# A change to a kernel

A Trainium2 kernel in Tile for eight cores. Each change is traced through the code before it is run; then its result is given, and at the end why.

## The inputs

From the reference program:

~~~python
kernel_name = 'mk_flamingo_gated_d1_seqx_r4_356e8e'
~~~

The reference program's inputs, by name, type and shape, before any split over the cores:

~~~text
x: bfloat16 [8, 256, 512]
ctx_2048: bfloat16 [8, 256, 512]
g_xattn: bfloat16 [1]
g_ffn: bfloat16 [1]
L0_xattn_theta_w: bfloat16 [128, 256]
L0_xattn_theta_b: bfloat16 [128]
L0_xattn_phi_w: bfloat16 [128, 256]
L0_xattn_phi_b: bfloat16 [128]
L0_xattn_g_w: bfloat16 [128, 256]
L0_xattn_g_b: bfloat16 [128]
L0_xattn_ln_gamma: bfloat16 [128, 512]
L0_xattn_ln_beta: bfloat16 [128, 512]
L0_xattn_out_w: bfloat16 [256, 128]
L0_xattn_out_b: bfloat16 [256]
L0_ffn_Wg: bfloat16 [8, 512, 512]
L0_ffn_Wu: bfloat16 [8, 512, 512]
L0_ffn_Wd: bfloat16 [8, 512, 512]
L0_ffn_Wr: bfloat16 [512, 8]
L0_ffn_temperature: bfloat16 [1]
~~~

## The kernel

This version passes the check below.

~~~python
from concourse import mybir
import concourse.bass as bass
from concourse.kernels.custom_comms.operand import DstId, remote_transfer
from concourse.libnrt import (
    TRN2_NUM_CORES_PER_NODE as NODE,
    PhysicalAddress,
    get_dma_mask_from_physical,
    logical_to_physical_core_id,
)
from concourse.masks import make_identity
F32 = mybir.dt.float32
BF = mybir.dt.bfloat16
ALU = mybir.AluOpType
ACT = mybir.ActivationFunctionType
AX = mybir.AxisListType
ENG = mybir.EngineType
CORES = ("core_a", "core_b", "hbm")
LOWER = 0.21231792754821915
CENTER = 0.36787944117144233
def input_shard_spec():
    return {"x": (CORES, None, None), "ctx_2048": (CORES, None, None)}
def kernel(tc, ins, outs):
    nc = tc.nc
    out = outs[0]
    V, S, G, T = nc.vector, nc.scalar, nc.gpsimd, nc.tensor
    HALF = [slice(0, 256), slice(256, 512)]
    with (
        tc.tile_pool(name="cst", bufs=1) as cst,
        tc.tile_pool(name="wk", bufs=2) as wk,
        tc.tile_pool(name="sm", bufs=1) as sm,
        tc.tile_pool(name="ps", bufs=6, space=bass.MemoryType.PSUM) as pp,
        tc.tile_pool(name="psy", bufs=1, space=bass.MemoryType.PSUM) as py,
    ):
        def bank(shape, dt=F32, nm="bk"):
            return pp.tile(shape, dt, name=nm, tag="p")
        def const(shape, dt, nm):
            return cst.tile(shape, dt, name=nm)
        ms = tc.manual_schedule(engines={ENG.PE, ENG.Activation, ENG.DVE, ENG.SP, ENG.Pool})
        ms.__enter__()
        xt = const([128, 2, 512], BF, "xt")
        ct = const([128, 2, 512], BF, "ct")
        xr = ins["x"][0].rearrange("(c p) t -> p c t", p=128)
        cr = ins["ctx_2048"][0].rearrange("(c p) t -> p c t", p=128)
        thw = const([128, 256], BF, "thw")
        phw = const([128, 256], BF, "phw")
        gw = const([128, 256], BF, "gw")
        oww = const([128, 2, 128], BF, "oww")
        gam = const([128, 512], BF, "gam")
        bet = const([128, 512], BF, "bet")
        wr = const([128, 4, 8], BF, "wr")
        bias = const([128, 4], BF, "bias")
        gbrow = const([1, 128], BF, "gbrow")
        gsc = const([128, 3], BF, "gsc")
        S.preload_act_table_set("natural_log_exp_and_others")
        nc.sync.dma_start(out=xt[:, 0, :], in_=xr[:, 0, :])
        nc.scalar.dma_start(out=xt[:, 1, :], in_=xr[:, 1, :])
        nc.sync.dma_start(out=phw[:], in_=ins["L0_xattn_phi_w"][:, :])
        nc.scalar.dma_start(out=thw[:], in_=ins["L0_xattn_theta_w"][:, :])
        nc.sync.dma_start(out=ct[:], in_=cr)
        nc.scalar.dma_start(out=bias[:, 0:1], in_=ins["L0_xattn_theta_b"][:].unsqueeze(1))
        nc.scalar.dma_start(out=bias[:, 1:2], in_=ins["L0_xattn_phi_b"][:].unsqueeze(1))
        nc.sync.dma_start(out=gw[:], in_=ins["L0_xattn_g_w"][:, :])
        nc.sync.dma_start(out=gbrow[:], in_=ins["L0_xattn_g_b"][:].unsqueeze(0))
        nc.sync.dma_start(out=gsc[:, 0:1], in_=ins["g_xattn"][:].unsqueeze(0).to_broadcast([128, 1]))
        nc.sync.dma_start(out=oww[:], in_=ins["L0_xattn_out_w"][:, :].rearrange("(c p) l -> p c l", p=128))
        nc.sync.dma_start(out=bet[:], in_=ins["L0_xattn_ln_beta"][:, :])
        nc.sync.dma_start(out=gam[:], in_=ins["L0_xattn_ln_gamma"][:, :])
        nc.sync.dma_start(out=wr[:], in_=ins["L0_ffn_Wr"][:, :].rearrange("(k p) e -> p k e", p=128))
        onesb = const([128, 128], BF, "onesb")
        V.memset(onesb[:], 1.0)
        eps = const([128, 1], F32, "eps")
        V.memset(eps[:], 1e-5)
        ones = const([128, 128], F32, "ones")
        V.memset(ones[:], 1.0 / 65536.0)
        cen = const([128, 1], F32, "cen")
        V.memset(cen[:], 0.5 - CENTER)
        ident = const([128, 128], BF, "ident")
        make_identity(nc, ident[:])
        bf32 = const([128, 4], F32, "bf32")
        tg = const([128, 2], F32, "tg")
        te = const([128, 3], F32, "te")
        one = const([128, 1], F32, "one")
        V.memset(one[:], 1.0)
        G.dma_start(out=gsc[:, 1:2], in_=ins["g_ffn"][:].unsqueeze(0).to_broadcast([128, 1]))
        G.dma_start(out=gsc[:, 2:3], in_=ins["L0_ffn_temperature"][:].unsqueeze(0).to_broadcast([128, 1]))
        G.dma_start(out=bias[:, 2:4], in_=ins["L0_xattn_out_b"][:].rearrange("(c p) -> p c", p=128))
        G.tensor_copy(bf32[:, 0:2], bias[:, 0:2])
        W = {}
        for e in range(8):
            for k in ("Wg", "Wu", "Wd"):
                t = const([128, 4, 512], BF, f"{k}{e}")
                nc.sync.dma_start(out=t[:], in_=ins["L0_ffn_" + k][e].rearrange("(c p) f -> p c f", p=128))
                W[k, e] = t
        def warm(n):
            wp = bank([128, 4, 128])
            for _ in range(n):
                T.matmul(wp[:], lhsT=onesb[:], rhs=onesb[:].unsqueeze(1).to_broadcast([128, 4, 128]),
                         start=True, stop=True)
        def stat_tiles(nm):
            return [sm.tile([128, 2, w], F32, name=nm + k) for w, k in ((12, "s"), (2, "m"), (1, "l"), (1, "r"))]
        def rstd(L, c):
            S.activation(L[2][:, c, :], L[1][:, c, 1:2], ACT.Ln, bias=eps[:])
            S.activation(L[3][:, c, :], L[2][:, c, :], ACT.Exp, scale=-0.5)
        def wtrans(src):
            ps = bank([128, 2, 128], BF)
            for c in range(2):
                T.transpose(ps[:, c, :], src(c), ident[:])
            return ps
        xn = const([128, 2, 512], BF, "xn")
        thT, phT, gT, oT = (const([128, 2, 128], BF, n) for n in ("thT", "phT", "gT", "oT"))
        L1 = stat_tiles("l1")
        warm(6)
        ph_p = wtrans(lambda c: phw[:, c * 128:(c + 1) * 128])
        th_p = wtrans(lambda c: thw[:, c * 128:(c + 1) * 128])
        warm(2)
        for c in range(2):
            V.bn_stats(out=L1[0][:, c, 0:6], in_=xt[:, c, :])
            V.bn_aggr(out=L1[1][:, c, :], in_=L1[0][:, c, 0:6])
        rstd(L1, 0)
        S.copy(phT[:], ph_p[:])
        rstd(L1, 1)
        def norm_x(c):
            V.tensor_scalar(out=xn[:, c, :], in0=xt[:, c, :], scalar1=L1[1][:, c, 0:1], scalar2=L1[3][:, c, :],
                            op0=ALU.subtract, op1=ALU.mult)
        norm_x(0)
        V.tensor_copy(thT[:], th_p[:])
        norm_x(1)
        ph, th = (const([128, 512], BF, n) for n in ("ph", "th"))
        thp, php = ([bank([128, 256]) for _ in range(2)] for _ in range(2))
        def theta(q):
            for c in range(2):
                T.matmul(thp[q][:], lhsT=thT[:, c, :], rhs=ct[:, c, HALF[q]], start=(c == 0), stop=(c == 1))
        theta(0)
        for c in range(2):
            for q in range(2):
                T.matmul(php[q][:], lhsT=phT[:, c, :], rhs=xn[:, c, HALF[q]], start=(c == 0), stop=(c == 1))
        theta(1)
        g_p = wtrans(lambda c: gw[:, c * 128:(c + 1) * 128])
        for dst, src, b, q in ((th, thp, 0, 0), (ph, php, 1, 0), (ph, php, 1, 1), (th, thp, 0, 1)):
            if b == q:
                S.activation(dst[:, HALF[q]], src[q][:], ACT.Identity, bias=bf32[:, b:b + 1])
            else:
                V.tensor_scalar(out=dst[:, HALF[q]], in0=src[q][:], scalar1=bf32[:, b:b + 1], scalar2=None,
                                op0=ALU.add)
        S.copy(gT[:], g_p[:])
        nmb = sm.tile([128, 4], BF, name="nmb")
        sp, sc, pT, tx = ([None] * 4 for _ in range(4))
        rb = sm.tile([128, 4], F32, name="rb")
        tn = const([128, 4, 128], F32, "tn")
        tst = sm.tile([128, 4, 2], F32, name="tst")
        tsq = const([128, 4, 128], F32, "tsq")
        tsl = [slice(i * 128, (i + 1) * 128) for i in range(4)]
        def score(i):
            sp[i] = py.tile([128, 512], F32, name="y0") if i == 2 else bank([128, 512])
            T.matmul(sp[i][:], lhsT=th[:, tsl[i]], rhs=ph[:], start=True, stop=True)
        def rowmax(i):
            V.tensor_reduce(out=nmb[:, i:i + 1], in_=sp[i][:], axis=AX.X, op=ALU.max, negate=True)
        def scoreT(i):
            sc[i] = bank([128, 4, 128])
            for j in range(4):
                T.matmul(sc[i][:, j, :], lhsT=ph[:, tsl[j]], rhs=th[:, tsl[i]], start=(j == 0), stop=False)
        def shift(i):
            T.matmul(sc[i][:], lhsT=nmb[:, i:i + 1].to_broadcast([128, 128]),
                     rhs=ident[:].unsqueeze(1).to_broadcast([128, 4, 128]), start=False, stop=True)
        def expo(i):
            pT[i] = wk.tile([128, 4, 128], BF, name="pT", bufs=4)
            S.activation(pT[i][:], sc[i][:], ACT.Exp)
        def apply(i):
            tx[i] = bank([128, 130])
            for j in range(4):
                T.matmul(tx[i][:, 0:129], lhsT=pT[i][:, j, :], rhs=gs[:, j, 0:129], start=(j == 0), stop=(j == 3))
        def recip(i):
            V.reciprocal(rb[:, i:i + 1], tx[i][:, 128:129])
        def norm(i):
            if i != 2:
                V.tensor_scalar(out=tn[:, i, :], in0=tx[i][:, 0:128], scalar1=rb[:, i:i + 1], scalar2=0.0,
                                op0=ALU.mult, op1=ALU.add, accum_out=tst[:, i, 0:1])
            else:
                S.activation(tn[:, i, :], tx[i][:, 0:128], ACT.Copy, scale=rb[:, i:i + 1], accum_out=tst[:, i, 0:1])
        def square(i):
            if i == 3:
                S.activation(tsq[:, i, :], tx[i][:, 0:128], ACT.Square, scale=rb[:, i:i + 1],
                             accum_out=tst[:, i, 1:2])
            else:
                V.scalar_tensor_tensor(out=tsq[:, i, :], in0=tn[:, i, :], scalar=1.0, in1=tn[:, i, :], op0=ALU.mult,
                                       op1=ALU.mult, accum_out=tst[:, i, 1:2])
        R = lambda n, sh=[128, 2, 8]: sm.tile(sh, F32, name=n)
        hit = R("hit", [128, 1])
        gs = const([128, 4, 130], BF, "gs")
        V.memset(gs[:, :, 128:130], 1.0)
        gp = py.tile([128, 4, 128], F32, name="y1")
        T.matmul(gp[:], lhsT=onesb[0:1, :], rhs=gbrow[:].unsqueeze(1).to_broadcast([1, 4, 128]),
                 start=True, stop=True)
        def project(js):
            for j in js:
                for c in range(2):
                    T.matmul(gp[:, j, :], lhsT=xn[:, c, tsl[j]], rhs=gT[:, c, :], start=False, stop=(c == 1),
                             skip_group_check=True)
        def weigh(i):
            shift(i)
            expo(i)
        for i in range(2):
            score(i)
            rowmax(i)
        o_p = wtrans(lambda c: oww[:, c, :])
        S.activation(te[:, 0:1], gsc[:, 0:1], ACT.Exp, scale=2.0)
        S.activation(te[:, 1:2], te[:, 0:1], ACT.Ln, bias=one[:])
        S.copy(oT[:], o_p[:])
        S.activation(te[:, 2:3], te[:, 1:2], ACT.Exp, scale=-1.0)
        S.activation(tg[:, 0:1], te[:, 2:3], ACT.Identity, scale=-2.0, bias=one[:])
        scoreT(0)
        project(range(4))
        S.copy(gs[:, :, 0:128], gp[:])
        score(2)
        rowmax(2)
        weigh(0)
        scoreT(1)
        score(3)
        rowmax(3)
        weigh(1)
        scoreT(2)
        weigh(2)
        apply(0)
        scoreT(3)
        weigh(3)
        recip(0)
        norm(0)
        square(0)
        apply(1)
        apply(2)
        recip(1)
        norm(1)
        recip(2)
        square(1)
        norm(2)
        apply(3)
        recip(3)
        square(3)
        square(2)
        norm(3)
        V.tensor_scalar(out=hit[:], in0=gsc[:, 2:3], scalar1=2.0, scalar2=None, op0=ALU.mult)
        V.reciprocal(hit[:], hit[:])
        gb_p = [bank([128, 4, 128], BF) for _ in range(2)]
        for i, src in enumerate((gam, bet)):
            for j in range(4):
                T.transpose(gb_p[i][:, j, :], src[:, tsl[j]], ident[:])
        gamT = const([128, 4, 128], BF, "gamT")
        nbeT = const([128, 4, 128], BF, "nbeT")
        tgi = const([128, 2, 128], BF, "tgi")
        own = const([128, 2, 128], BF, "own")
        sc32 = const([128, 1, 128], F32, "sc32")
        G.tensor_scalar(out=sc32[:, 0, :], in0=ident[:], scalar1=tg[:, 0:1], scalar2=None, op0=ALU.mult)
        G.tensor_copy(tgi[:, 0, :], sc32[:, 0, :])
        G.tensor_tensor(out=tgi[:, 1, :], in0=sc32[:, 0, :], in1=tgi[:, 0, :], op=ALU.subtract)
        G.tensor_scalar(out=own[:], in0=oT[:], scalar1=tg[:, 0:1], scalar2=None, op0=ALU.mult)
        wrt = const([128, 3, 4, 8], BF, "wrt")
        wr32 = const([128, 4, 8], F32, "wr32")
        G.tensor_scalar(out=wrt[:, 0], in0=wr[:], scalar1=-1.0, scalar2=None, op0=ALU.mult)
        G.tensor_scalar(out=wr32[:], in0=wr[:], scalar1=tg[:, 0:1], scalar2=None, op0=ALU.mult)
        G.tensor_copy(wrt[:, 1], wr32[:])
        G.tensor_tensor(out=wrt[:, 2], in0=wr32[:], in1=wrt[:, 1], op=ALU.subtract)
        S.copy(gamT[:], gb_p[0][:])
        S.activation(nbeT[:], gb_p[1][:], ACT.Copy, scale=-1.0)
        y = [py.tile([128, 512], F32, name=f"y{c}") for c in range(2)]
        ysb = const([128, 2, 512], F32, "ysb")
        w32 = sm.tile([128, 2, 8], F32, name="w32")
        obias = const([128, 2], F32, "obias")
        G.tensor_scalar(out=obias[:], in0=bias[:, 2:4], scalar1=tg[:, 0:1], scalar2=None, op0=ALU.mult)
        def base(c, lo, hi):
            mms = [(ident[:], xt[:, c, :])]
            mms += [(tgi[:, 0, :], ct[:, c, :]), (own[:, c, :], bet[:]), (tgi[:, 1, :], ct[:, c, :])]
            for i in range(lo, hi):
                T.matmul(y[c][:], lhsT=mms[i][0], rhs=mms[i][1], start=(i == 0), stop=(i == 3))
        mm = sm.tile([128, 2], F32, name="mm")
        nv = sm.tile([128, 3], F32, name="nv")
        base(0, 0, 2)
        mep = bank([128, 4, 2])
        T.matmul(mep[:], lhsT=ones[:], rhs=tst[:], start=True, stop=True)
        base(0, 2, 4)
        base(1, 0, 4)
        V.tensor_reduce(out=mm[:], in_=mep[:].rearrange("p i k -> p k i"), axis=AX.X, op=ALU.add)
        V.scalar_tensor_tensor(out=nv[:, 0:1], in0=mm[:, 0:1], scalar=mm[:, 0:1], in1=mm[:, 1:2],
                               op0=ALU.mult, op1=ALU.subtract)
        S.activation(nv[:, 1:2], nv[:, 0:1], ACT.Ln, scale=-1.0, bias=eps[:])
        S.activation(nv[:, 2:3], nv[:, 1:2], ACT.Exp, scale=-0.5)
        w1 = const([128, 4, 128], F32, "w1")
        hn = const([128, 4, 128], BF, "hn")
        h = const([128, 512], BF, "h")
        V.scalar_tensor_tensor(out=w1[:], in0=tn[:], scalar=mm[:, 0:1], in1=gamT[:], op0=ALU.subtract, op1=ALU.mult)
        for q in range(2):
            js = slice(2 * q, 2 * q + 2)
            V.scalar_tensor_tensor(out=hn[:, js, :], in0=w1[:, js, :], scalar=nv[:, 2:3], in1=nbeT[:, js, :],
                                   op0=ALU.mult, op1=ALU.max)
        xcT = const([128, 2, 4, 256], BF, "xcT")
        xc_p = [bank([128, 4, 256], BF) for _ in range(2)]
        def turn(i, c):
            for k in range(4):
                T.transpose(xc_p[i][:, k, c * 128:(c + 1) * 128], (xt, ct)[i][:, c, tsl[k]], ident[:])
        for q in range(2):
            turn(0, q)
            hp = bank([128, 2, 128], BF)
            for j in range(2):
                T.transpose(hp[:, j, :], hn[:, 2 * q + j, :], ident[:])
            V.tensor_copy(h[:, HALF[q]], hp[:])
        S.copy(xcT[:, 0], xc_p[0][:])
        turn(1, 0)
        hw = bank([128, 8])
        for i, (src, w) in enumerate(((hn, wr), (nbeT, wrt[:, 0]))):
            for k in range(4):
                T.matmul(hw[:], lhsT=src[:, k, :], rhs=w[:, k, :], start=(i == 0 and k == 0), stop=(i == 1 and k == 3))
        hw2 = const([128, 2, 8], BF, "hw2")
        S.copy(hw2[:, 0, :], hw[:])
        V.tensor_tensor(out=hw2[:, 1, :], in0=hw[:], in1=hw2[:, 0, :], op=ALU.subtract)
        L2 = stat_tiles("l2")
        mv2, rs2 = L2[1], L2[3]
        for c in range(2):
            for q in range(2):
                T.matmul(y[c][:, HALF[q]], lhsT=own[:, c, :], rhs=h[:, HALF[q]], start=False, stop=True,
                         skip_group_check=True)
        turn(1, 1)
        S.copy(xcT[:, 1], xc_p[1][:])
        sw_p = bank([128, 8])
        for k in range(4):
            T.matmul(sw_p[:], lhsT=onesb[:], rhs=wr[:, k, :], start=(k == 0), stop=(k == 3))
        sw = sm.tile([128, 8], F32, name="sw")
        lp = bank([128, 2, 8])
        for c in range(2):
            mms = [(xcT[:, 0, k, c * 128:(c + 1) * 128], wr[:, k, :]) for k in range(4)]
            mms += [(own[:, c, :], hw2[:, p, :]) for p in range(2)]
            mms += [(xcT[:, 1, k, c * 128:(c + 1) * 128], wrt[:, p, k, :]) for k in range(4) for p in (1, 2)]
            for i, (a, b) in enumerate(mms):
                T.matmul(lp[:, c, :], lhsT=a, rhs=b, start=(i == 0), stop=(i == len(mms) - 1))
        warm(2)
        xb = const([128, 2, 512], BF, "xb")
        xT = const([128, 4, 256], BF, "xT")
        for c in range(2):
            V.bn_stats(out=L2[0][:, c, 0:6], in_=y[c][:])
            if c == 0:
                V.bn_aggr(out=mv2[:, c, :], in_=L2[0][:, c, 0:6])
                rstd(L2, c)
        def norm_y(c, sl=slice(0, 512)):
            V.tensor_scalar(out=xb[:, c, sl], in0=y[c][:, sl], scalar1=mv2[:, c, 0:1], scalar2=rs2[:, c, :],
                            op0=ALU.subtract, op1=ALU.mult)
        def transpose_x(src, c, dst, eng):
            xp = bank([128, 4, 128], BF)
            for k in range(4):
                T.transpose(xp[:, k, :], src[:, c, tsl[k]], ident[:])
            eng(dst[:, :, c * 128:(c + 1) * 128], xp[:])
        for k in range(4):
            norm_y(0, tsl[k])
            if k == 0:
                V.bn_aggr(out=mv2[:, 1, :], in_=L2[0][:, 1, 0:6])
                rstd(L2, 1)
        def quarter(k):
            xp = bank([128, 128], BF)
            T.transpose(xp[:], xb[:, 0, tsl[k]], ident[:])
            S.copy(xT[:, k, 0:128], xp[:])
        for k in range(3):
            quarter(k)
        norm_y(1)
        hts = {}
        pending = []
        def flush(keep=0):
            while len(pending) > keep:
                pending.pop(0)()
        def gate_up(e, t0, n, side=None):
            ts = slice(t0, t0 + n)
            nf = 512 // n
            hr = wk.tile([128, 4, n], BF, name=f"hr{n}", bufs=7 if n == 128 else 4)
            hts[e, t0] = hr
            for f2 in range(4 // nf):
                g = bank([128, nf, n])
                uu = bank([128, nf, n])
                for dst, w in ((g, W["Wg", e]), (uu, W["Wu", e])):
                    for q in range(nf):
                        f = f2 * nf + q
                        for k in range(4):
                            T.matmul(dst[:, q, :], lhsT=w[:, k, f * 128:(f + 1) * 128], rhs=xT[:, k, ts],
                                     start=(k == 0), stop=(k == 3))
                        if side is not None and dst is uu and q == nf // 2 - 1:
                            next(side, None)
                    flush()
                    if side is not None:
                        next(side, None)
                    flush()
                def evac(g=g, uu=uu, f2=f2):
                    sg = wk.tile([128, nf, n], BF, name=f"sg{n}", bufs=3)
                    S.activation(sg[:], g[:], ACT.Silu)
                    V.tensor_tensor(out=hr[:, f2 * nf:(f2 + 1) * nf, :], in0=sg[:], in1=uu[:], op=ALU.mult)
                pending.append(evac)
        def first_gate_up(side):
            hr = wk.tile([128, 4, 128], BF, name="hr128", bufs=7)
            hts[0, 0] = hr
            g, uu = bank([128, 4, 128]), bank([128, 4, 128])
            for k in range(4):
                if k == 1:
                    quarter(3)
                    S.preload_act_table_set("silu_and_others")
                if k == 3:
                    next(side, None)
                for dst, w in ((g, W["Wg", 0]), (uu, W["Wu", 0])):
                    for f in range(4):
                        T.matmul(dst[:, f, :], lhsT=w[:, k, tsl[f]], rhs=xT[:, k, 0:128], start=(f == 0 and k == 0),
                                 stop=(k == 3), skip_group_check=f > 0)
            def evac():
                sg = wk.tile([128, 4, 128], BF, name="sg128", bufs=3)
                S.activation(sg[:], g[:], ACT.Silu)
                V.tensor_tensor(out=hr[:], in0=sg[:], in1=uu[:], op=ALU.mult)
            pending.append(evac)
        def add_in(dp, e, c, sl, to=None):
            V.scalar_tensor_tensor(out=ysb[:, c, sl] if to is None else to, in0=dp, scalar=w32[:, c, e:e + 1],
                                   in1=ysb[:, c, sl], op0=ALU.mult, op1=ALU.add)
        def down(e, t0, n, to=None, alt=0, cs=None):
            ht = hts[e, t0]
            for c in cs or range(t0 // 128, (t0 + n) // 128):
                dp = py.tile([128, 512], F32, name=f"y{c ^ alt}")
                for f in range(4):
                    T.matmul(dp[:], lhsT=ht[:, f, c * 128 - t0:(c + 1) * 128 - t0], rhs=W["Wd", e][:, f, :],
                             start=(f == 0), stop=(f == 3))
                pending.append(lambda dp=dp, c=c: add_in(dp[:], e, c, slice(0, 512), to))
        def router():
            th2, z, z2, dist, wz, fm, wt, m8 = [R(n) for n in ("th2", "z", "z2", "dist", "wz", "fm", "wt", "m8")]
            ab = R("ab", [128, 2, 2, 8])
            s1, ne = R("s1", [128, 2]), R("ne", [128, 2])
            bc = lambda a: a[:].unsqueeze(2).to_broadcast([128, 2, 8])
            transpose_x(xb, 1, xT, V.tensor_copy)
            yield
            lg, rh = R("lg"), R("rh", [128, 2, 1])
            V.tensor_copy(sw[:], sw_p[:])
            V.tensor_scalar(out=rh[:], in0=rs2[:], scalar1=hit[:], scalar2=None, op0=ALU.mult)
            for c in range(2):
                V.scalar_tensor_tensor(out=lg[:, c, :], in0=sw[:], scalar=mv2[:, c, 0:1], in1=lp[:, c, :],
                                       op0=ALU.mult, op1=ALU.subtract, reverse1=True)
                S.activation(th2[:, c, :], lg[:, c, :], ACT.Tanh, scale=rh[:, c, :])
            yield
            S.activation(dist[:], th2[:], ACT.Abs, scale=0.5, bias=cen[:])
            S.activation(ab[:, 0], dist[:], ACT.Tanh, scale=5.0)
            S.activation(ab[:, 1], dist[:], ACT.Tanh, scale=0.5 / 0.3)
            S.activation(tg[:, 1:2], gsc[:, 1:2], ACT.Tanh)
            V.tensor_scalar(out=z[:], in0=th2[:], scalar1=2.0 * LOWER - 1.0, scalar2=None, op0=ALU.is_ge)
            V.scalar_tensor_tensor(out=z2[:], in0=th2[:], scalar=0.0, in1=z[:], op0=ALU.is_le, op1=ALU.mult)
            V.tensor_scalar(out=ab[:], in0=ab[:], scalar1=1.0, scalar2=None, op0=ALU.add)
            V.reciprocal(ab[:], ab[:])
            V.tensor_scalar(out=ab[:], in0=ab[:], scalar1=2.0, scalar2=-1.0, op0=ALU.mult, op1=ALU.add)
            yield
            for c in range(2):
                V.max(out=m8[:, c, :], in_=ab[:, 1, c, :])
            V.tensor_tensor(out=wz[:], in0=ab[:, 0], in1=z2[:], op=ALU.mult)
            V.memset(m8[:, :, 2:8], -1.0)
            V.tensor_reduce(out=s1[:], in_=wz[:], axis=AX.X, op=ALU.add)
            for c in range(2):
                V.match_replace(out=fm[:, c, :], in_to_replace=m8[:, c, :], in_values=ab[:, 1, c, :], imm_value=0.0)
            V.tensor_scalar(out=ne[:], in0=s1[:], scalar1=1e-8, scalar2=None, op0=ALU.is_lt)
            V.tensor_tensor(out=fm[:], in0=ab[:, 1], in1=fm[:], op=ALU.subtract)
            V.tensor_tensor(out=fm[:], in0=fm[:], in1=bc(ne), op=ALU.mult)
            yield
            V.tensor_tensor(out=wt[:], in0=fm[:], in1=wz[:], op=ALU.add)
            V.tensor_reduce(out=s1[:], in_=wt[:], axis=AX.X, op=ALU.add)
            V.tensor_scalar(out=s1[:], in0=s1[:], scalar1=1e-8, scalar2=None, op0=ALU.max)
            V.reciprocal(s1[:], s1[:])
            V.tensor_scalar(out=s1[:], in0=s1[:], scalar1=tg[:, 1:2], scalar2=None, op0=ALU.mult)
            V.tensor_tensor(out=w32[:], in0=wt[:], in1=bc(s1), op=ALU.mult)
            yield
            S.activation(ysb[:, 0, :], y[0][:], ACT.Identity, bias=obias[:, 0:1])
            yield
            S.activation(ysb[:, 1, :], y[1][:], ACT.Identity, bias=obias[:, 1:2])
        steps = [(0, 0, 128), (0, 128, 128)] + [(e, 0, 256) for e in range(1, 5)] + [(e, 0, 128) for e in (5, 6, 7)]
        fin = [(e, 128, 128) for e in (5, 6, 7)]
        AHEAD = 4
        PIECES = [(0, slice(0, 512)), (1, HALF[0]), (1, HALF[1])]
        ob = [const([128, p[1].stop - p[1].start], BF, f"ob{i}") for i, p in enumerate(PIECES)]
        every = [[const([128, 4, p[1].stop - p[1].start], BF, f"every{i}{k}") for k in range(2)]
                 for i, p in enumerate(PIECES)]
        r = router()
        first_gate_up(r)
        for s in steps[1:AHEAD]:
            gate_up(*s, side=r)
        for _ in r:
            pass
        main = len(steps) - AHEAD
        for i, s in enumerate(steps[:main]):
            down(*s)
            gate_up(*steps[i + AHEAD])
        down(*steps[main], cs=[0])
        gate_up(*fin[0])
        for i, s in enumerate(steps[main + 1:]):
            down(*s, alt=(i + 1) % 2, to=ob[0][:] if i == 2 else None)
            flush(1)
        gate_up(*fin[1])
        gate_up(*fin[2])
        def down_half(i, q):
            e = 4 + i
            ht = hts[4, 0][:, :, 128:256] if i == 0 else hts[e, 128]
            dp = bank([128, 256])
            for f in range(4):
                T.matmul(dp[:], lhsT=ht[:, f, :], rhs=W["Wd", e][:, f, HALF[q]], start=(f == 0), stop=(f == 3))
            pending.append(lambda: add_in(dp[:], e, 1, HALF[q], ob[1 + q][:] if i == 3 else None))
        for k, iq in enumerate(((0, 0), (1, 0), (0, 1), (2, 0), (3, 0), (1, 1), (2, 1), (3, 1))):
            down_half(*iq)
            flush(k == 0)
        ms.__exit__(None, None, None)
        with tc.collective(replica_groups=[list(range(8))], shared_outs=[t[:] for p in every for t in p], sems=6) as cc:
            for arm in tc.SwitchCoreId([ENG.Pool], n=256):
                rank = arm.logical % 8
                phys = lambda r: logical_to_physical_core_id(
                    (arm.logical - rank + r) % NODE, arm.node_id_4 & 1, trn_type="TRN2")
                dst = phys(0)
                pa = PhysicalAddress.from_phys(dst)
                mask = lambda r: get_dma_mask_from_physical(phys(r), dst)
                if rank == 0:
                    cc.wait_entry_barrier(synchronizes=[every[0][0][:]])
                for i in range(3):
                    if rank:
                        cc.remote_dma_fused([remote_transfer(
                            dst_ids=[DstId(rid=pa.rid, pnc=pa.pnc)], dma_engine_mask=mask(rank),
                            remote_sem=cc.sems[2 * i + rank // 4].sem, src=ob[i][:],
                            dst=every[i][rank // 4][:, rank % 4, :])])
                    else:
                        for k in range(2):
                            cc.wait_inc(cc.sems[2 * i + k],
                                        sum(bin(mask(r)).count("1") for r in range(max(1, 4 * k), 4 * k + 4)),
                                        acquire=[every[i][k][:]])
        pid = nc.sync.partition_id()
        with tc.If(pid == 0):
            for i, (c, sl) in enumerate(PIECES):
                rows = out[:, c * 128:(c + 1) * 128, sl].rearrange("r p t -> p r t")
                nc.sync.dma_start(out=rows[:, 0, :], in_=ob[i][:])
                nc.sync.dma_start(out=rows[:, 1:4, :], in_=every[i][0][:, 1:4, :])
                nc.sync.dma_start(out=rows[:, 4:8, :], in_=every[i][1][:])
~~~

## The check

Each version is built for the chip and then run in the instruction-level simulator with its race detector on. The run must end, and the outputs must be finite and agree with the reference within bounds. A version can fail by a data race, a semaphore race, a deadlock, NaN or inf, wrong values, a read of memory that it has not written, or a refusal by the build. The simulator fills memory that was never written with NaN and refuses most reads of bytes that still belong to an earlier tile. Tile gives a tile its slot at its first write; tiles of one tag take their slots in the order in which the code first writes them, while other ready work may be reordered; a deadlock over slots is found when the kernel is built.

## Change 1, to the kernel above

~~~diff
--- before.py
+++ after.py
@@ -271,12 +271,21 @@
             mms += [(tgi[:, 0, :], ct[:, c, :]), (own[:, c, :], bet[:]), (tgi[:, 1, :], ct[:, c, :])]
             for i in range(lo, hi):
                 T.matmul(y[c][:], lhsT=mms[i][0], rhs=mms[i][1], start=(i == 0), stop=(i == 3))
+        xcT = const([128, 2, 4, 256], BF, "xcT")
+        xc_p = [bank([128, 4, 256], BF)] + [None] * 2
+        def turn(i, c):
+            for k in range(4):
+                dst = xc_p[1 + c][:, k, :] if i else xc_p[0][:, k, c * 128:(c + 1) * 128]
+                T.transpose(dst, (xt, ct)[i][:, c, tsl[k]], ident[:])
         mm = sm.tile([128, 2], F32, name="mm")
         nv = sm.tile([128, 3], F32, name="nv")
         base(0, 0, 2)
         mep = bank([128, 4, 2])
         T.matmul(mep[:], lhsT=ones[:], rhs=tst[:], start=True, stop=True)
         base(0, 2, 4)
+        turn(0, 0)
+        turn(0, 1)
+        S.copy(xcT[:, 0], xc_p[0][:])
         base(1, 0, 4)
         V.tensor_reduce(out=mm[:], in_=mep[:].rearrange("p i k -> p k i"), axis=AX.X, op=ALU.add)
         V.scalar_tensor_tensor(out=nv[:, 0:1], in0=mm[:, 0:1], scalar=mm[:, 0:1], in1=mm[:, 1:2],
@@ -291,38 +300,45 @@
             js = slice(2 * q, 2 * q + 2)
             V.scalar_tensor_tensor(out=hn[:, js, :], in0=w1[:, js, :], scalar=nv[:, 2:3], in1=nbeT[:, js, :],
                                    op0=ALU.mult, op1=ALU.max)
-        xcT = const([128, 2, 4, 256], BF, "xcT")
-        xc_p = [bank([128, 4, 256], BF) for _ in range(2)]
-        def turn(i, c):
-            for k in range(4):
-                T.transpose(xc_p[i][:, k, c * 128:(c + 1) * 128], (xt, ct)[i][:, c, tsl[k]], ident[:])
+        hw = bank([128, 8])
+        hw2 = const([128, 2, 8], BF, "hw2")
+        def through(src, w, ks, start=False, stop=False):
+            for k in ks:
+                T.matmul(hw[:], lhsT=src[:, k, :], rhs=w[:, k, :], start=start and k == ks[0], stop=stop and k == ks[-1])
         for q in range(2):
-            turn(0, q)
             hp = bank([128, 2, 128], BF)
             for j in range(2):
                 T.transpose(hp[:, j, :], hn[:, 2 * q + j, :], ident[:])
             V.tensor_copy(h[:, HALF[q]], hp[:])
-        S.copy(xcT[:, 0], xc_p[0][:])
-        turn(1, 0)
-        hw = bank([128, 8])
-        for i, (src, w) in enumerate(((hn, wr), (nbeT, wrt[:, 0]))):
-            for k in range(4):
-                T.matmul(hw[:], lhsT=src[:, k, :], rhs=w[:, k, :], start=(i == 0 and k == 0), stop=(i == 1 and k == 3))
-        hw2 = const([128, 2, 8], BF, "hw2")
-        S.copy(hw2[:, 0, :], hw[:])
-        V.tensor_tensor(out=hw2[:, 1, :], in0=hw[:], in1=hw2[:, 0, :], op=ALU.subtract)
+            if q == 0:
+                through(nbeT, wrt[:, 0], range(4), start=True)
+        through(hn, wr, range(4), stop=True)
         L2 = stat_tiles("l2")
         mv2, rs2 = L2[1], L2[3]
+        def ctx_part(c):
+            xc_p[1 + c] = bank([128, 4, 128], BF)
+            turn(1, c)
+            S.copy(xcT[:, 1, :, c * 128:(c + 1) * 128], xc_p[1 + c][:])
+        ctx_part(0)
         for c in range(2):
             for q in range(2):
                 T.matmul(y[c][:, HALF[q]], lhsT=own[:, c, :], rhs=h[:, HALF[q]], start=False, stop=True,
                          skip_group_check=True)
-        turn(1, 1)
-        S.copy(xcT[:, 1], xc_p[1][:])
+        ctx_part(1)
         sw_p = bank([128, 8])
         for k in range(4):
             T.matmul(sw_p[:], lhsT=onesb[:], rhs=wr[:, k, :], start=(k == 0), stop=(k == 3))
         sw = sm.tile([128, 8], F32, name="sw")
+        xb = const([128, 2, 512], BF, "xb")
+        xT = const([128, 4, 256], BF, "xT")
+        for c in range(2):
+            V.bn_stats(out=L2[0][:, c, 0:6], in_=y[c][:])
+            if c == 0:
+                V.tensor_copy(hw2[:, 0, :], hw[:])
+                V.bn_aggr(out=mv2[:, c, :], in_=L2[0][:, c, 0:6])
+                V.tensor_tensor(out=hw2[:, 1, :], in0=hw[:], in1=hw2[:, 0, :], op=ALU.subtract)
+                rstd(L2, c)
+        warm(3)
         lp = bank([128, 2, 8])
         for c in range(2):
             mms = [(xcT[:, 0, k, c * 128:(c + 1) * 128], wr[:, k, :]) for k in range(4)]
@@ -330,14 +346,6 @@
             mms += [(xcT[:, 1, k, c * 128:(c + 1) * 128], wrt[:, p, k, :]) for k in range(4) for p in (1, 2)]
             for i, (a, b) in enumerate(mms):
                 T.matmul(lp[:, c, :], lhsT=a, rhs=b, start=(i == 0), stop=(i == len(mms) - 1))
-        warm(2)
-        xb = const([128, 2, 512], BF, "xb")
-        xT = const([128, 4, 256], BF, "xT")
-        for c in range(2):
-            V.bn_stats(out=L2[0][:, c, 0:6], in_=y[c][:])
-            if c == 0:
-                V.bn_aggr(out=mv2[:, c, :], in_=L2[0][:, c, 0:6])
-                rstd(L2, c)
         def norm_y(c, sl=slice(0, 512)):
             V.tensor_scalar(out=xb[:, c, sl], in0=y[c][:, sl], scalar1=mv2[:, c, 0:1], scalar2=rs2[:, c, :],
                             op0=ALU.subtract, op1=ALU.mult)
@@ -396,7 +404,7 @@
                 if k == 1:
                     quarter(3)
                     S.preload_act_table_set("silu_and_others")
-                if k == 3:
+                if k == 2:
                     next(side, None)
                 for dst, w in ((g, W["Wg", 0]), (uu, W["Wu", 0])):
                     for f in range(4):
~~~

### Trace

1. The hunks, in order.
   - Hunk 1 moves `xcT` and `turn` up. `xc_p` becomes `[bank([128, 4, 256], BF)] + [None] * 2` (tag "p"). `turn(0, 0)`, `turn(0, 1)` and `S.copy(xcT[:, 0], xc_p[0][:])` now sit between `base(0, 2, 4)` and `base(1, 0, 4)`.
   - Hunk 2 creates `hw` before the `hp` loop and splits its eight matmuls into two `through` calls, nbeT first. It replaces the second [128,4,256] bank with two [128,4,128] banks in `ctx_part`, and moves the `xb`, `xT` and `bn_stats` block above `lp`. The `hw2` high half goes to VectorE, and `warm(3)` precedes `lp`.
   - Hunk 3 deletes the old `warm(2)` and the old statistics block.
   - Hunk 4 moves the first `next(side, None)` from `k == 3` to `k == 2`.

2. Indices of `turn`. For i=0 the destination is `xc_p[0][:, k, c * 128:(c + 1) * 128]`: k=0, c=0 gives columns 0-127, and k=3, c=1 gives columns 128-255 of row 3. The tile is 4 x 256 x 2 = 2048 bytes, exactly one bank. For i=1 the destination is `xc_p[1 + c][:, k, :]`, 128 wide in a 1024-byte tile. Is the `None` ever indexed? `xc_p[1 + c] = bank([128, 4, 128], BF)` stands directly before `turn(1, c)`, which closes it. Every transpose writes an even, contiguous 128-element run starting on a 4-byte boundary, so the pair-writing rule for 2-byte transposes does no harm.

3. Coverage of `xcT`. `S.copy(xcT[:, 0], xc_p[0][:])` follows both `turn(0, ...)` calls, so all 4 x 256 elements are written. `S.copy(xcT[:, 1, :, c * 128:(c + 1) * 128], xc_p[1 + c][:])` fills columns 0-127 for c=0 and 128-255 for c=1. The `lp` matmuls read `xcT[:, 0, k, ...]` and `xcT[:, 1, k, ...]` later in program order. No byte is read unwritten.

4. Does splitting `hw` keep the sum? First call: `through(nbeT, wrt[:, 0], range(4), start=True)`. At k=0 `start and k == ks[0]` is true; at k=1..3 it is false; stop is false throughout. Then hp for q=1 is transposed. Then `through(hn, wr, range(4), stop=True)` has start false for all k, and stop at k=3. The sum is nbeT·(−wr) + hn·wr, the former sum in another order. The Trainium skill's PSUM page says that a 2-byte transpose clears bits in its own bank, so the question is whether hp can share `hw`'s bank between the calls. `hw` is live until its VectorE reads, and a PSUM tile is padded to one bank, so the second hp has another slot. The partial sum survives. nbeT was written by `S.activation(nbeT[:], ...)` and `wrt[:, 0]` by GpSimd earlier.

5. `hw2` on VectorE. `V.tensor_copy(hw2[:, 0, :], hw[:])` reads one PSUM operand and writes SBUF bf16. `V.tensor_tensor(... in0=hw[:], in1=hw2[:, 0, :] ...)` has one PSUM and one SBUF input, which keeps to the limit of one PSUM tensor input. Both are issued before the `lp` matmuls that read `hw2[:, p, :]`. The same-engine read after write is an ordinary tile dependency that receives its semaphore.

6. Could the VectorE order make a cycle? VectorE issues `bn_stats` on y[0], the hw2 copy, `bn_aggr`, the subtraction, then `bn_stats` on y[1]. The first waits for the own·h matmuls into y[0], which stand on TensorE before `sw_p` and `lp`. `lp` waits for hw2. TensorE's earlier work needs `hn` and the `h` copies, placed earlier on VectorE, and the `xc_p` slots. ScalarE's two ctx copies wait for transposes only. All arrows point backward in program order.

7. ScalarE around the early copy. `S.copy(xcT[:, 0], ...)` now precedes the two `nv` activations. It waits for `turn(0, 1)`, which stands behind `base(0, 2, 4)` on TensorE. That needs tgi, own and bet; those come from GpSimd and DMA work that waits on earlier ScalarE results (`tg`, `oT`), not on nv. `mep` waits on `tst`, complete after `norm(3)`. There is no loop.

8. PSUM slots, six for tag "p", by first write: gb0, gb1, mep, xc0, hp0, hw, hp1, xc1, xc2, sw_p, wp, lp, q0, q1, q2, g, uu, q3, xp, then g' of the next step. A strict rotation would hand sw_p's slot to g. But in the passing order sw_p, lp, wp, q0, q1, q2, g, g is likewise the sixth after sw_p, while sw_p is read only in `router`. The allocator therefore takes a free slot, as the language describes.
   - Counted live at each first write: gb0 and gb1 are freed by the ScalarE copies; mep and xc0 make 2, and both end before hp0.
   - hw with hp1 is 2; hw with xc1 is 2; hw, xc2 at most 3 with an undrained neighbour; hw and sw_p are 2.
   - hw is released by the subtraction, before wp. Then sw_p and wp, sw_p and lp, and each quarter makes 3.
   - g and uu with sw_p and lp make 4, q3 makes 5, and xp makes at most 6 while q3 drains.
   - g' comes with sw_p, lp, g and uu: 5. Then `flush()` runs the first evacuation before the next router step, which reads sw_p and lp.

   No first write needs a slot whose last reader is issued later.

9. `next(side, None)` at `k == 2`. The first router step transposes `xb[:, 1]`, written by `norm_y(1)` before `first_gate_up`, and copies to `xT[:, :, 128:256]`. The matmuls read `xT[:, k, 0:128]`, so the bytes differ. `quarter(3)` at k=1 still precedes k=3. The open groups g and uu hold their own banks, so the transposes leave their bits alone. The number of router steps is unchanged, so the later yields fall where they did.

10. y groups and `lp`. `base(0, ...)` and `base(1, ...)` keep their start and stop flags, with transposes to other banks between. The own·h matmuls still use start=False on y[c], and both statistics blocks follow them. `bn_aggr` for c=1 remains at k==0 of the `norm_y` loop, after the moved `bn_stats`. `warm(3)` writes a tile that nobody reads, as the earlier warm calls do.

11. Weighing. No unordered access, missing writer, illegal operand or slot cycle was found. The riskiest new access is the second half of the `hw` accumulation across an intervening transpose, closed by `hw` remaining a live one-bank tile until `V.tensor_tensor(out=hw2[:, 1, :], ...)`. Next is the slot pressure at xp, closed by the live count in step 8. The forecast is a pass.

Verdict before the run: it passes the check (chance of passing: 88 in 100).

### Result

The version passed the check.

## Why change 1 passed

A near version read memory that it had not written, or went out of bounds:

~~~text
concourse.bass_interp.WorkerFailure: Worker process crashed during simulation: 1 (exit code 1), 2 (exit code 1), 3 (exit code 1), 4 (exit code 1), 5 (exit code 1), 6 (exit code 1), 7 (exit code 1), 8 (exit code 1)
Worker 1 raised RuntimeError: Attempt to read data for sbuf tensor hw2_439 (id: 89) accessed memory that's uninitialized
(The other workers' errors are in this exception's `raised`, and on stderr.)
~~~

From that version to this one:

~~~diff
--- before.py
+++ after.py
@@ -330,12 +330,4 @@
             T.matmul(sw_p[:], lhsT=onesb[:], rhs=wr[:, k, :], start=(k == 0), stop=(k == 3))
         sw = sm.tile([128, 8], F32, name="sw")
-        warm(3)
-        lp = bank([128, 2, 8])
-        for c in range(2):
-            mms = [(xcT[:, 0, k, c * 128:(c + 1) * 128], wr[:, k, :]) for k in range(4)]
-            mms += [(own[:, c, :], hw2[:, p, :]) for p in range(2)]
-            mms += [(xcT[:, 1, k, c * 128:(c + 1) * 128], wrt[:, p, k, :]) for k in range(4) for p in (1, 2)]
-            for i, (a, b) in enumerate(mms):
-                T.matmul(lp[:, c, :], lhsT=a, rhs=b, start=(i == 0), stop=(i == len(mms) - 1))
         xb = const([128, 2, 512], BF, "xb")
         xT = const([128, 4, 256], BF, "xT")
@@ -347,4 +339,12 @@
                 V.tensor_tensor(out=hw2[:, 1, :], in0=hw[:], in1=hw2[:, 0, :], op=ALU.subtract)
                 rstd(L2, c)
+        warm(3)
+        lp = bank([128, 2, 8])
+        for c in range(2):
+            mms = [(xcT[:, 0, k, c * 128:(c + 1) * 128], wr[:, k, :]) for k in range(4)]
+            mms += [(own[:, c, :], hw2[:, p, :]) for p in range(2)]
+            mms += [(xcT[:, 1, k, c * 128:(c + 1) * 128], wrt[:, p, k, :]) for k in range(4) for p in (1, 2)]
+            for i, (a, b) in enumerate(mms):
+                T.matmul(lp[:, c, :], lhsT=a, rhs=b, start=(i == 0), stop=(i == len(mms) - 1))
         def norm_y(c, sl=slice(0, 512)):
             V.tensor_scalar(out=xb[:, c, sl], in0=y[c][:, sl], scalar1=mv2[:, c, 0:1], scalar2=rs2[:, c, :],
~~~

The riskiest point is who fills `hw2` before `lp` reads it. The kernel before the change wrote both halves directly after the `hw` matmuls, well ahead of `lp`. The change moves those writes into the statistics loop, as `V.tensor_copy(hw2[:, 0, :], hw[:])` and `V.tensor_tensor(out=hw2[:, 1, :], ...)`. That is safe only because the same change also moves that loop above `warm(3)` and `lp`. The matmuls with `(own[:, c, :], hw2[:, p, :])`, the fifth and sixth of 14 for each `c`, therefore come after both writes in the code, and the tracked dependency makes TensorE wait.

The near version had the same `hw2` lines but left `lp` above the loop. Tile takes dependencies from the order in which the code issues accesses, so a read placed ahead of its only writers has nothing to wait for. Its run reports an uninitialized read of `hw2_439`. The message does not name the instruction, but the code leaves only the `lp` matmuls, since the only other reader of `hw2`, the subtraction, follows the copy that fills the half it reads. The two hunks move `warm(3)` and `lp` below the writers, and no writer changes. The deciding rule, that bytes must be written before they are read, is the check's, and the message shows it applied.

The split `hw` sum also holds: `start` falls only on the first `nbeT` matmul, and the intervening transpose writes another tile's bank.

On a chip. No chip run of this version is shown, and a pass in the simulator leaves that open.

The trace in hindsight. The forecast was right. Step 5 decided it: both `hw2` writes are "issued before the `lp` matmuls that read `hw2[:, p, :]`", exactly what the near version lacked. Step 6 adds that those writes wait on nothing issued later. Step 11 ranked the `hw` accumulation and the slots above this access, though step 5 had already closed it. Recounted, `g` is the sixth tag "p" tile after `sw_p` in both orders, and `sw_p`, `lp`, `g`, `uu`, the last quarter and `xp` make six. Step 8 infers from the passing order that the allocator takes any free slot; the successful build settles that no slot deadlock arises here.

To carry over. When a change moves a tile's only writes into a later block, list every reader of that tile and check that each still stands after the writes in issue order; a reader left above them has no dependency to wait on and reads unwritten bytes.
